# Tidying of the sync engine's load code (adjacency tile waits, the transposed-x loads) and the GpSimd row wait in the layer-norm step

A Trainium2 kernel in raw Bass, reviewed for correctness before it was run.

## The reference

~~~python
import numpy as np
import jax
import jax.numpy as jnp
def _softmax(x, axis=-1):
    return jax.nn.softmax(x, axis=axis)
def _gelu(x):
    return jax.nn.gelu(x, approximate=True)
def _silu(x):
    return jax.nn.silu(x)
def _sigmoid(x):
    return jax.nn.sigmoid(x)
def _layernorm(x, axis=-1, eps=1e-05):
    m = jnp.mean(x, axis=axis, keepdims=True)
    v = jnp.var(x, axis=axis, keepdims=True)
    return (x - m) / jnp.sqrt(v + eps)
def _scatter_add(tgt, idx, src, axis=0):
    return tgt.at[idx].add(src)
def _segment_sum(src, seg, n):
    return jax.ops.segment_sum(src, seg, n)
kernel_name = 'mk_adj_resnorm_d1_adj_r2_239278'
def setup_inputs(seed: int=0):
    np.random.seed(seed)
    _w = jnp.asarray
    def _rec_inputs():
        import jax
        import jax.numpy as jnp
        _gk = jax.random.key(seed)
        x = -0.0002928 + 1 * jax.random.normal(jax.random.fold_in(_gk, 1), (2048, 256), jnp.float32)
        _a = jax.random.bernoulli(jax.random.fold_in(_gk, 2), 0.00390625, (2048, 2048))
        _a = jnp.logical_or(_a, jnp.swapaxes(_a, -1, -2))
        _a = jnp.logical_or(_a, jnp.eye(2048, dtype=bool))
        _af = _a.astype(jnp.float32)
        _af = _af * jax.random.uniform(jax.random.fold_in(_gk, 3), (2048, 2048), jnp.float32, 0.05, 0.0541998)
        adj = _af
        return (x, adj)
    x, adj = _rec_inputs()
    def _L0_gnn_setup():
        import jax, jax.numpy as jnp
        import numpy as np
        import math
        N = 4096
        D_IN = 256
        D_H = 256
        def _layer(x, cooccur, wq, bq, wk, bk, wv, bv, scale):
            q = x @ wq.T + bq
            k = x @ wk.T + bk
            v = x @ wv.T + bv
            att = jax.nn.softmax(jnp.einsum('ac,bc->ab', q, k) * scale, axis=-1)
            att = att + cooccur
            return jax.nn.relu(att @ v)
        key = jax.random.key(seed)
        ks = jax.random.split(key, 18)
        s_in = 1.0 / math.sqrt(D_IN)
        s_h = 1.0 / math.sqrt(D_H)
        f32 = jnp.float32
        return {'x': jax.random.normal(ks[0], (N, D_IN), dtype=f32), 'cooccur': jax.random.normal(ks[1], (N, N), dtype=f32) * 0.01, 'wq0': jax.random.normal(ks[2], (D_H, D_IN), dtype=f32) * s_in, 'bq0': jnp.zeros((D_H,), dtype=f32), 'wk0': jax.random.normal(ks[3], (D_H, D_IN), dtype=f32) * s_in, 'bk0': jnp.zeros((D_H,), dtype=f32), 'wv0': jax.random.normal(ks[4], (D_H, D_IN), dtype=f32) * s_in, 'bv0': jnp.zeros((D_H,), dtype=f32), 'wres': jax.random.normal(ks[5], (D_H, D_IN), dtype=f32) * s_in, 'bres': jnp.zeros((D_H,), dtype=f32), 'wq1': jax.random.normal(ks[6], (D_H, D_H), dtype=f32) * s_h, 'bq1': jnp.zeros((D_H,), dtype=f32), 'wk1': jax.random.normal(ks[7], (D_H, D_H), dtype=f32) * s_h, 'bk1': jnp.zeros((D_H,), dtype=f32), 'wv1': jax.random.normal(ks[8], (D_H, D_H), dtype=f32) * s_h, 'bv1': jnp.zeros((D_H,), dtype=f32)}
    _L0_gnn_all = _L0_gnn_setup()
    _L0_gnn_in = {k: v for k, v in _L0_gnn_all.items() if k in ('wq0', 'bq0', 'wk0', 'bk0', 'wv0', 'bv0', 'wres', 'bres', 'wq1', 'bq1', 'wk1', 'bk1', 'wv1', 'bv1')}
    del _L0_gnn_all
    return {'x': x, 'adj': adj, 'L0_gnn_wq0': _L0_gnn_in['wq0'], 'L0_gnn_bq0': _L0_gnn_in['bq0'], 'L0_gnn_wk0': _L0_gnn_in['wk0'], 'L0_gnn_bk0': _L0_gnn_in['bk0'], 'L0_gnn_wv0': _L0_gnn_in['wv0'], 'L0_gnn_bv0': _L0_gnn_in['bv0'], 'L0_gnn_wres': _L0_gnn_in['wres'], 'L0_gnn_bres': _L0_gnn_in['bres'], 'L0_gnn_wq1': _L0_gnn_in['wq1'], 'L0_gnn_bq1': _L0_gnn_in['bq1'], 'L0_gnn_wk1': _L0_gnn_in['wk1'], 'L0_gnn_bk1': _L0_gnn_in['bk1'], 'L0_gnn_wv1': _L0_gnn_in['wv1'], 'L0_gnn_bv1': _L0_gnn_in['bv1']}
def reference(x, adj, L0_gnn_wq0, L0_gnn_bq0, L0_gnn_wk0, L0_gnn_bk0, L0_gnn_wv0, L0_gnn_bv0, L0_gnn_wres, L0_gnn_bres, L0_gnn_wq1, L0_gnn_bq1, L0_gnn_wk1, L0_gnn_bk1, L0_gnn_wv1, L0_gnn_bv1):
    import jax
    import jax.numpy as jnp
    def _L0_gnn_ref(x, cooccur, wq0, bq0, wk0, bk0, wv0, bv0, wres, bres, wq1, bq1, wk1, bk1, wv1, bv1):
        import jax, jax.numpy as jnp
        import numpy as np
        import math
        N = 4096
        D_IN = 256
        D_H = 256
        def _layer(x, cooccur, wq, bq, wk, bk, wv, bv, scale):
            q = x @ wq.T + bq
            k = x @ wk.T + bk
            v = x @ wv.T + bv
            att = jax.nn.softmax(jnp.einsum('ac,bc->ab', q, k) * scale, axis=-1)
            att = att + cooccur
            return jax.nn.relu(att @ v)
        scale = 1.0 / math.sqrt(D_H)
        x = _layer(x, cooccur, wq0, bq0, wk0, bk0, wv0, bv0, scale) + (x @ wres.T + bres)
        x = _layer(x, cooccur, wq1, bq1, wk1, bk1, wv1, bv1, scale) + x
        return x
    x = _layernorm(x + _L0_gnn_ref(x, adj, L0_gnn_wq0, L0_gnn_bq0, L0_gnn_wk0, L0_gnn_bk0, L0_gnn_wv0, L0_gnn_bv0, L0_gnn_wres, L0_gnn_bres, L0_gnn_wq1, L0_gnn_bq1, L0_gnn_wk1, L0_gnn_bk1, L0_gnn_wv1, L0_gnn_bv1), axis=-1)
    return x
_drawn_inputs = setup_inputs
def setup_inputs(seed=0):
    import zlib
    import numpy as np
    out = dict(_drawn_inputs(seed))
    spreads = {'L0_gnn_bq0': (0.0, 0.8),
     'L0_gnn_bk0': (0.0, 0.8),
     'L0_gnn_bv0': (0.0, 0.1),
     'L0_gnn_bres': (0.0, 0.1),
     'L0_gnn_bq1': (0.0, 0.8),
     'L0_gnn_bk1': (0.0, 0.8),
     'L0_gnn_bv1': (0.0, 0.1)}
    factors = {}
    for name, (base, spread) in spreads.items():
        noise = np.random.default_rng([zlib.crc32(name.encode()), seed]).standard_normal(out[name].shape)
        drawn = base * np.exp(spread * noise) if base else spread * noise
        out[name] = jnp.asarray(drawn.astype(out[name].dtype))
    for name, factor in factors.items():
        out[name] = (out[name] * factor).astype(out[name].dtype)
    return out
~~~

## The kernel before

This version passed the check below.

~~~python
from contextlib import ExitStack
import concourse.bass as bass
from concourse import mybir
from concourse.alu_op_type import AluOpType as ALU
F32 = mybir.dt.float32
F32R = mybir.dt.float32r
ACT = mybir.ActivationFunctionType
AX = mybir.AxisListType
P = 128
N = 2048
D = 256
CC = D // P
TILES = N // P
PAIRS = TILES // 2
PAIR = 2 * P
BANK = 512
ROUNDS = N // BANK
BLOCKS = BANK // P
LAYERS = 2
DMA = 16
EPS = 1e-5
Q_SCALE = D ** -0.5
NEXT_WEIGHTS = {3: 0, 4: 1, 5: 2}
NEXT_EARLY = {TILES: (0, 1), TILES + 1: (2,), TILES + 2: (3, 4, 5, 6, 7)}
LATE = ((0, 1), (2, 3, 4), (5, 6, 7))
LATE_X = [{p: (p,) for p in range(8)}, {2: (0,), 3: (1,), 4: (2,), 5: (3,), 6: (4, 5), 7: (6, 7)}]
PARTS = ((0, 0), (1, 0), (0, 1))
WK, WQ, WV, WRES = range(4)
def two_layer_attention(nc, x, xT, adj, weights, cols, rows, ident_in, out):
    with ExitStack() as ctx:
        def sb(name, shape, dt=F32):
            return ctx.enter_context(nc.sbuf_tensor(name, shape, dt))
        def sem(name):
            return ctx.enter_context(nc.semaphore(name))
        x_t = sb("x_t", [P, CC, N])
        q_all = sb("q_all", [P, CC, N])
        k_hl = sb("k_hl", [P, 2, CC, N], F32R)
        v_hl = sb("v_hl", [P, 2, TILES * D], F32R)
        x1 = sb("x1", [P, TILES * D])
        w_hl = sb("w_hl", [P, 2, 4, CC, D], F32R)
        mixT = sb("mixT", [P, 2, 2, TILES, P], F32R)
        x_hl = sb("x_hl", [P, 2, 2, CC, PAIR], F32R)
        probs = sb("probs", [P, N])
        mix = sb("mix", [P, 2, N])
        ident = sb("ident", [P, P])
        q_hl = sb("q_hl", [P, 2, 2, CC, P], F32R)
        x_row = sb("x_row", [P, 2, D])
        y = sb("y", [P, 2, D])
        y_norm = sb("y_norm", [P, 2, D])
        b_col = sb("b_col", [P, LAYERS, 2, CC])
        bq_scaled = sb("bq_scaled", [P, LAYERS, CC])
        b_row = sb("b_row", [P, 3, D])
        chunk_max = sb("chunk_max", [P, 2, ROUNDS])
        neg_max = sb("neg_max", [P, 2])
        row_sum = sb("row_sum", [P, 2])
        inv_sum = sb("inv_sum", [P, 2])
        stats = sb("stats", [P, 2, 6])
        mean_var = sb("mean_var", [P, 2, 2])
        var_eps = sb("var_eps", [P, 2])
        inv_std = sb("inv_std", [P, 2])
        minus_half = sb("minus_half", [P, 1])
        eps = sb("eps", [P, 1])
        v_sum = [y, y_norm, x_row]
        late_x = mixT.rearrange("p s h t a -> p (s h t a)").rearrange("p (h c n) -> p h c n", h=2, c=CC)
        w_raw = [[mix[:, 1, w * CC * D:(w + 1) * CC * D].rearrange("p (c n) -> p c n", c=CC) for w in range(4)],
                 [x_row[:], y_norm[:], x_row[:]]]
        psum = ctx.enter_context(nc.psum_tensor("psum", [P, 8, BANK], F32))
        scores_ps = psum[:, 0:ROUNDS, :]
        turned_ps = psum[:, ROUNDS:ROUNDS + 2, :]
        mixed_ps = psum[:, 6, 0:D]
        x1T_ps = psum[:, 7, 0:D]
        def early_ps(which, par):
            return psum[:, 2 * par + which, :]
        def late_ps(which, par):
            return psum[:, 4 + 2 * par + which, :]
        w_loaded = [sem(f"w_loaded{i}") for i in range(4)]
        b_loaded = sem("b_loaded")
        w_hi_done, w_lo_done = sem("w_hi_done"), sem("w_lo_done")
        bq_done = sem("bq_done")
        x_loaded = [sem(f"x_loaded{i}") for i in range(2)]
        x_hi_done, x_lo_done = sem("x_hi_done"), sem("x_lo_done")
        late_hi_done, late_lo_done = sem("late_hi_done"), sem("late_lo_done")
        q_made, k_made, v_made, r_made = (sem(f"{n}_made") for n in "qkvr")
        q_kept, k_hi_kept = sem("q_kept"), sem("k_hi_kept")
        k_lo_kept, v_summed, r_kept = sem("k_lo_kept"), sem("v_summed"), sem("r_kept")
        v_hi_kept, v_lo_kept = sem("v_hi_kept"), sem("v_lo_kept")
        q_hi_ready, q_lo_ready = sem("q_hi_ready"), sem("q_lo_ready")
        scored = sem("scored")
        chunk_maxed, maxed = sem("chunk_maxed"), sem("maxed")
        exped = sem("exped")
        inverted = sem("inverted")
        adj_loaded = [sem(f"adj_loaded{i}") for i in range(2)]
        combined = sem("combined")
        turned = sem("turned")
        mix_hi, mix_lo = sem("mix_hi"), sem("mix_lo")
        mixed = sem("mixed")
        y_ready = sem("y_ready")
        x1_kept = sem("x1_kept")
        x1_turned = sem("x1_turned")
        x1T_kept = sem("x1T_kept")
        row_loaded = [sem(f"row_loaded{i}") for i in range(2)]
        x_added = sem("x_added")
        stats_made, moments_made = sem("stats_made"), sem("moments_made")
        eps_added, std_made = sem("eps_added"), sem("std_made")
        consts_made = sem("consts_made")
        normed = sem("normed")
        stored = [sem(f"stored{i}") for i in range(2)]
        block = ctx.enter_context(nc.Block())
        def on(t):
            return {"tile": t < TILES, "previous": 1 <= t <= TILES,
                    "second": 2 <= t <= TILES + 1, "third": 3 <= t <= TILES + 2,
                    "next": 1 <= t < TILES - 1}
        def over_steps(eng, step):
            for t in range(6):
                step(t, t % 2, on(t))
            with eng.Fori(3, TILES // 2 - 1) as i:
                for par in range(2):
                    step(i * 2 + par, par, on(6))
            for t in range(TILES - 2, TILES + 3):
                step(t, t % 2, on(t))
        @block.sync
        def _(sp):
            xT_v = xT.rearrange("(c p) n -> p c n", p=P)
            def load_weight(layer, w):
                sp.dma_start(w_raw[layer][w], weights[layer][w].rearrange("(c p) n -> p c n", p=P))\
                    .then_inc(w_loaded[w], DMA)
            def load_adj(layer, t):
                if layer or t:
                    sp.wait_ge(turned, (layer * TILES + t - 1) * ROUNDS) if layer else sp.wait_ge(w_lo_done, 4)
                sp.dma_start(mix[:, t], adj[t * P:(t + 1) * P, :]).then_inc(adj_loaded[t], DMA)
            load_weight(0, WK)
            sp.dma_start(x_t[:, :, 0:PAIR], xT_v[:, :, 0:PAIR]).then_inc(x_loaded[0], DMA)
            load_weight(0, WQ)
            sp.dma_start(x_t[:, :, PAIR:2 * PAIR], xT_v[:, :, PAIR:2 * PAIR]).then_inc(x_loaded[1], DMA)
            load_weight(0, WV)
            load_weight(0, WRES)
            with sp.Fori(1, PAIRS // 2) as i:
                for par in range(2):
                    cols_ = bass.ds((i * 2 + par) * PAIR, PAIR)
                    sp.wait_ge(x_loaded[par], i * DMA)
                    sp.dma_start(x_t[:, :, cols_], xT_v[:, :, cols_]).then_inc(x_loaded[par], DMA)
            for layer in range(LAYERS):
                load_adj(layer, 0)
                load_adj(layer, 1)
                with sp.Fori(1, TILES // 2) as i:
                    for par in range(2):
                        t = i * 2 + par
                        sp.wait_ge(turned, (t + (layer * TILES - 1)) * ROUNDS)
                        sp.dma_start(mix[:, par], adj[bass.ds(t * P, P), :])\
                            .then_inc(adj_loaded[par], DMA)
        @block.gpsimd
        def _(pool):
            pool.dma_start(b_col[:], cols).then_inc(b_loaded, DMA)
            for i, b in enumerate(rows):
                pool.dma_start(b_row[:, i], b.partition_broadcast(P)).then_inc(b_loaded, DMA)
            pool.dma_start(ident[:], ident_in).then_inc(b_loaded, DMA)
            pool.memset(minus_half[:], -0.5).then_inc(consts_made, 1)
            pool.memset(eps[:], EPS).then_inc(consts_made, 1)
            def keep_v_lo(layer):
                for p in range(PAIRS):
                    pool.wait_ge(v_hi_kept, layer * PAIRS + p + 1)
                    at = slice(p * 2 * D, (p + 1) * 2 * D)
                    pool.tensor_tensor(v_hl[:, 1, at], v_sum[p % 3].rearrange("p h c -> p (h c)"),
                                       v_hl[:, 0, at].bitcast(F32), ALU.subtract).then_inc(v_lo_kept, 1)
            def keep_x1(t, par):
                pool.wait_ge(y_ready, t + 1)
                pool.tensor_copy(x1[:, bass.ds(t * D, D)], y[:, par]).then_inc(x1_kept, 1)
            def norm_step(t, par):
                if isinstance(t, int):
                    pool.wait_ge(row_loaded[par], DMA * (t // 2 + 1))
                else:
                    pool.wait_ge(row_loaded[par], (t + (2 - par)) * (DMA // 2))
                pool.tensor_tensor(x_row[:, par], x_row[:, par], x1[:, bass.ds(t * D, D)], ALU.add)\
                    .then_inc(x_added, 1)
                pool.wait_ge(moments_made, t + 1)
                pool.tensor_tensor(var_eps[:, par:par + 1], mean_var[:, par, 1:2], eps[:], ALU.add)\
                    .then_inc(eps_added, 1)
                pool.wait_ge(eps_added, t + 1)
                pool.tensor_tensor(inv_std[:, par:par + 1], var_eps[:, par:par + 1], minus_half[:],
                                   ALU.pow).then_inc(std_made, 1)
            keep_v_lo(0)
            with pool.Fori(0, TILES // 2) as i:
                for par in range(2):
                    keep_x1(i * 2 + par, par)
            keep_v_lo(1)
            pool.wait_ge(consts_made, 2)
            with pool.Fori(0, TILES // 2) as i:
                for par in range(2):
                    norm_step(i * 2 + par, par)
        @block.scalar
        def _(act):
            def load_next_weight(w):
                if w in (WK, WQ):
                    act.wait_ge(v_lo_kept, PAIRS)
                if w == WV:
                    act.wait_ge(w_lo_done, 4 + WK + 1)
                act.dma_start(w_raw[1][w], weights[1][w].rearrange("(c p) n -> p c n", p=P))\
                    .then_inc(w_loaded[w], DMA)
            def split_weight(layer, w):
                act.wait_ge(w_loaded[w], DMA * (layer + 1))
                nc.scalar.activation(w_hl[:, 0, w], w_raw[layer][w], ACT.Copy).then_inc(w_hi_done, 1)
            def split_x(layer, p):
                if p >= 2:
                    act.wait_ge(q_made, layer * PAIRS + p - 1)
                if layer == 0:
                    act.wait_ge(x_loaded[p % 2], (p // 2 + 1) * DMA)
                else:
                    act.wait_ge(x1T_kept, 2 * p + 2)
                nc.scalar.activation(x_hl[:, p % 2, 0], x_t[:, :, p * PAIR:(p + 1) * PAIR], ACT.Copy)\
                    .then_inc(x_hi_done, 1)
            def split_late_x(layer, p):
                at = slice(p * PAIR, (p + 1) * PAIR)
                if layer == 0:
                    act.wait_ge(x_loaded[p % 2], (p // 2 + 1) * DMA)
                else:
                    act.wait_ge(x1T_kept, 2 * p + 2)
                    act.wait_ge(mixed, TILES)
                nc.scalar.activation(late_x[:, 0, :, at], x_t[:, :, at], ACT.Copy).then_inc(late_hi_done, 1)
            def keep_early(layer, p):
                m = layer * PAIRS + p
                at = slice(p * PAIR, (p + 1) * PAIR)
                act.wait_ge(k_made, m + 1)
                for cc in range(CC):
                    ins = nc.scalar.activation(k_hl[:, 0, cc, at], early_ps(WK, p % 2)[:, cc * PAIR:(cc + 1) * PAIR],
                                               ACT.Identity, bias=b_col[:, layer, 1, cc:cc + 1])
                ins.then_inc(k_hi_kept, 1)
                act.wait_ge(q_made, m + 1)
                for cc in range(CC):
                    ins = nc.scalar.activation(q_all[:, cc, at], early_ps(WQ, p % 2)[:, cc * PAIR:(cc + 1) * PAIR],
                                               ACT.Identity, bias=bq_scaled[:, layer, cc:cc + 1], scale=Q_SCALE)
                ins.then_inc(q_kept, 1)
            def keep_late(layer, p):
                act.wait_ge(v_summed, layer * PAIRS + p + 1)
                nc.scalar.activation(v_hl[:, 0, p * 2 * D:(p + 1) * 2 * D],
                                     v_sum[p % 3].rearrange("p h c -> p (h c)"), ACT.Copy)\
                    .then_inc(v_hi_kept, 1)
            def split_q(layer, t, par):
                n = t + layer * TILES
                if not isinstance(t, int) or n >= 2:
                    act.wait_ge(scored, (n - 1) * ROUNDS)
                nc.scalar.activation(q_hl[:, par, 0], q_all[:, :, bass.ds(t * P, P)], ACT.Copy)\
                    .then_inc(q_hi_ready, 1)
            def mix_hi_round(layer, t, par, j):
                n = t + layer * TILES
                act.wait_ge(turned, n * ROUNDS + (j + 1))
                if not isinstance(t, int) or n >= 2:
                    if j == 0:
                        act.wait_ge(mixed, n - 1)
                nc.scalar.activation(mixT[:, par, 0, BLOCKS * j:BLOCKS * (j + 1), :],
                                     turned_ps[:, j % 2, :].rearrange("p (k a) -> p k a", a=P),
                                     ACT.Copy).then_inc(mix_hi, 1)
            def step(layer, t, par, on):
                n = t + layer * TILES
                if layer == 1 and (not isinstance(t, int) or t >= 4):
                    store(t - 4, par)
                first = isinstance(t, int) and t < 2
                if first and on["next"]:
                    split_q(layer, t + 1, 1 - par)
                if isinstance(t, int) and t == 2:
                    if layer == 1:
                        act.wait_ge(v_lo_kept, LAYERS * PAIRS)
                        load_row(0, 0)
                    for j in range(ROUNDS):
                        mix_hi_round(layer, 0, 0, j)
                if layer == 0 and isinstance(t, int) and t == 2:
                    load_next_weight(WK)
                    load_next_weight(WQ)
                if layer == 0 and isinstance(t, int) and t == 4:
                    load_next_weight(WV)
                if on["previous"] and not first:
                    mix_hi_round(layer, t - 1, 1 - par, 0)
                if on["tile"]:
                    act.wait_ge(maxed, n + 1)
                    if not isinstance(t, int) or n >= 1:
                        act.wait_ge(combined, n * ROUNDS)
                    nc.scalar.activation(probs[:], scores_ps.rearrange("p j n -> p (j n)"), ACT.Exp,
                                         bias=neg_max[:, par:par + 1], scale=1.0,
                                         accum_out=row_sum[:, par:par + 1]).then_inc(exped, 1)
                if first:
                    for p in LATE[t + 1]:
                        keep_late(layer, p)
                if on["next"] and not first:
                    split_q(layer, t + 1, 1 - par)
                if on["previous"] and not first:
                    mix_hi_round(layer, t - 1, 1 - par, 1)
                if layer == 0 and isinstance(t, int) and t == TILES + 2:
                    early(1, (3,))
                if layer == 0 and on["third"]:
                    act.wait_ge(x1_turned, t - 2)
                    nc.scalar.activation(x_t[:, :, bass.ds((t - 3) * P, P)],
                                         x1T_ps.rearrange("p (c a) -> p c a", c=CC), ACT.Copy)\
                        .then_inc(x1T_kept, 1)
                if on["previous"] and not first:
                    mix_hi_round(layer, t - 1, 1 - par, 2)
                    mix_hi_round(layer, t - 1, 1 - par, 3)
                    if layer == 1:
                        load_row(t - 1, 1 - par)
                if layer == 0 and isinstance(t, int) and t in NEXT_WEIGHTS:
                    split_weight(1, NEXT_WEIGHTS[t])
                if layer == 0 and isinstance(t, int) and t == TILES - 2:
                    split_x(1, 0)
                    split_x(1, 1)
                if layer == 0 and isinstance(t, int) and t in NEXT_EARLY:
                    early(1, [p for p in NEXT_EARLY[t] if p != 3])
            def load_row(t, par):
                if not isinstance(t, int) or t >= 2:
                    act.wait_ge(y_ready, t + (TILES - 1))
                act.dma_start(x_row[:, par], x[bass.ds(t * P, P), :]).then_inc(row_loaded[par], DMA)
            def store(t, par):
                act.wait_ge(normed, t + 1)
                act.dma_start(out[bass.ds(t * P, P), :], y_norm[:, par]).then_inc(stored[par], DMA)
            def early(layer, pairs):
                for p in pairs:
                    if p == 0 and layer == 0:
                        split_x(layer, 0)
                        split_weight(0, WQ)
                        split_x(layer, 1)
                        split_weight(0, WV)
                        split_weight(0, WRES)
                        act.wait_ge(b_loaded, 5 * DMA)
                        act.wait_ge(bq_done, 1)
                    if p == PAIRS - 1:
                        split_q(layer, 0, 0)
                        split_q(layer, 1, 1)
                    keep_early(layer, p)
                    if p + 2 < PAIRS:
                        split_x(layer, p + 2)
                    for late in LATE_X[layer].get(p, ()):
                        split_late_x(layer, late)
            split_weight(0, WK)
            early(0, range(PAIRS))
            for layer in range(LAYERS):
                for p in LATE[0]:
                    keep_late(layer, p)
                over_steps(act, lambda t, par, on, layer=layer: step(layer, t, par, on))
            for t in range(TILES - 1, TILES):
                store(t, t % 2)
            for par in range(2):
                act.wait_ge(stored[par], DMA * (TILES // 2))
        @block.vector
        def _(dve):
            def split_weight(layer, w):
                dve.wait_ge(w_hi_done, 4 * layer + w + 1)
                nc.vector.tensor_tensor(w_hl[:, 1, w], w_raw[layer][w], w_hl[:, 0, w].bitcast(F32),
                                        ALU.subtract).then_inc(w_lo_done, 1)
            def split_x(layer, p):
                dve.wait_ge(x_hi_done, layer * PAIRS + p + 1)
                nc.vector.tensor_tensor(x_hl[:, p % 2, 1], x_t[:, :, p * PAIR:(p + 1) * PAIR],
                                        x_hl[:, p % 2, 0].bitcast(F32), ALU.subtract).then_inc(x_lo_done, 1)
            def split_late_x(layer, p):
                at = slice(p * PAIR, (p + 1) * PAIR)
                dve.wait_ge(late_hi_done, layer * PAIRS + p + 1)
                nc.vector.tensor_tensor(late_x[:, 1, :, at], x_t[:, :, at], late_x[:, 0, :, at].bitcast(F32),
                                        ALU.subtract).then_inc(late_lo_done, 1)
            def keep_early(layer, p):
                at = slice(p * PAIR, (p + 1) * PAIR)
                dve.wait_ge(k_hi_kept, layer * PAIRS + p + 1)
                for cc in range(CC):
                    ins = nc.vector.scalar_tensor_tensor(
                        k_hl[:, 1, cc, at], early_ps(WK, p % 2)[:, cc * PAIR:(cc + 1) * PAIR],
                        b_col[:, layer, 1, cc:cc + 1], k_hl[:, 0, cc, at].bitcast(F32),
                        ALU.add, ALU.subtract)
                ins.then_inc(k_lo_kept, 1)
            def keep_late(layer, p):
                m = layer * PAIRS + p
                dve.wait_ge(v_made, m + 1)
                if p >= 3:
                    dve.wait_ge(v_lo_kept, m - 2)
                if layer == 1 and p == 0:
                    dve.wait_ge(x1_kept, TILES)
                for h in range(2):
                    ins = nc.vector.tensor_tensor(v_sum[p % 3][:, h], late_ps(1, p % 2)[:, h * D:(h + 1) * D],
                                                  b_row[:, 2 * layer], ALU.add)
                ins.then_inc(v_summed, 1)
                if layer == 0:
                    for h in range(2):
                        ins = nc.vector.tensor_tensor(x1[:, (2 * p + h) * D:(2 * p + h + 1) * D],
                                                      late_ps(0, p % 2)[:, h * D:(h + 1) * D],
                                                      b_row[:, 1], ALU.add)
                    ins.then_inc(r_kept, 1)
            def early(layer, pairs):
                for p in pairs:
                    if p == 0 and layer == 0:
                        split_x(layer, 0)
                        split_weight(0, WQ)
                        split_x(layer, 1)
                        split_weight(0, WV)
                        split_weight(0, WRES)
                        dve.wait_ge(b_loaded, 5 * DMA)
                        nc.vector.tensor_scalar(bq_scaled[:], b_col[:, :, 0, :], Q_SCALE, None, ALU.mult)\
                            .then_inc(bq_done, 1)
                    if p == PAIRS - 1:
                        split_q(layer, 0, 0)
                        split_q(layer, 1, 1)
                    keep_early(layer, p)
                    if p + 2 < PAIRS:
                        split_x(layer, p + 2)
                    for late in LATE_X[layer].get(p, ()):
                        split_late_x(layer, late)
            def split_q(layer, t, par):
                n = t + layer * TILES
                dve.wait_ge(q_hi_ready, n + 1)
                nc.vector.tensor_tensor(q_hl[:, par, 1], q_all[:, :, bass.ds(t * P, P)],
                                        q_hl[:, par, 0].bitcast(F32), ALU.subtract).then_inc(q_lo_ready, 1)
            def max_chunk(n, par, j):
                dve.wait_ge(scored, n * ROUNDS + (j + 1))
                nc.vector.reduce_max(chunk_max[:, par, j:j + 1], scores_ps[:, j, :], AX.X)\
                    .then_inc(chunk_maxed, 1)
            def invert(n, par):
                dve.wait_ge(exped, n + 1)
                nc.vector.reciprocal(inv_sum[:, par:par + 1], row_sum[:, par:par + 1]).then_inc(inverted, 1)
            def combine(n, par, j):
                if j == 0:
                    dve.wait_ge(inverted, n + 1)
                    if isinstance(n, int):
                        dve.wait_ge(adj_loaded[par], DMA * (n // 2 + 1))
                    else:
                        dve.wait_ge(adj_loaded[par], (n + (2 - par)) * (DMA // 2))
                at = slice(j * BANK, (j + 1) * BANK)
                nc.vector.scalar_tensor_tensor(mix[:, par, at], probs[:, at], inv_sum[:, par:par + 1],
                                               mix[:, par, at], ALU.mult, ALU.add).then_inc(combined, 1)
            def mix_lo_round(n, par, j):
                dve.wait_ge(mix_hi, n * ROUNDS + (j + 1))
                nc.vector.tensor_tensor(mixT[:, par, 1, BLOCKS * j:BLOCKS * (j + 1), :],
                                        turned_ps[:, j % 2, :].rearrange("p (k a) -> p k a", a=P),
                                        mixT[:, par, 0, BLOCKS * j:BLOCKS * (j + 1), :].bitcast(F32),
                                        ALU.subtract).then_inc(mix_lo, 1)
            def add_residual(layer, t, par):
                n = t + layer * TILES
                dve.wait_ge(mixed, n + 1)
                if layer == 0 and (not isinstance(t, int) or t >= 2):
                    dve.wait_ge(x1_kept, t - 1)
                    dve.wait_ge(x1_turned, t - 1)
                if layer == 1 and (not isinstance(t, int) or t >= 2):
                    dve.wait_ge(normed, t - 1)
                if layer == 1:
                    dve.wait_ge(x_added, t + 1)
                residual = x_row[:, par] if layer else x1[:, bass.ds(t * D, D)]
                nc.vector.scalar_tensor_tensor(y[:, par], mixed_ps, 0.0, residual, ALU.max, ALU.add)\
                    .then_inc(y_ready, 1)
            def statistics(t, par):
                dve.wait_ge(y_ready, t + (TILES + 1))
                nc.vector.bn_stats(stats[:, par], y[:, par]).then_inc(stats_made, 1)
            def moments(t, par):
                nc.vector.bn_aggr(mean_var[:, par], stats[:, par]).then_inc(moments_made, 1)
            def normalize(t, par):
                dve.wait_ge(std_made, t + 1)
                if isinstance(t, int):
                    if t >= 2:
                        dve.wait_ge(stored[par], DMA * (t // 2))
                else:
                    dve.wait_ge(stored[par], (t - par) * (DMA // 2))
                nc.vector.tensor_scalar(y_norm[:, par], y[:, par], mean_var[:, par, 0:1],
                                        inv_std[:, par:par + 1], ALU.subtract, ALU.mult).then_inc(normed, 1)
            def step(layer, t, par, on):
                n = t + layer * TILES
                first = isinstance(t, int) and t < 2
                tail = isinstance(t, int) and t >= TILES
                if tail and t == TILES:
                    add_residual(layer, t - 3, 1 - par)
                for j in range(ROUNDS):
                    if on["previous"] and j < 2:
                        combine(n - 1, 1 - par, 2 + j)
                    if on["third"] and not tail and j == 2:
                        add_residual(layer, t - 3, 1 - par)
                    if on["tile"]:
                        max_chunk(n, par, j)
                    if j == ROUNDS - 1 and on["tile"]:
                        dve.wait_ge(chunk_maxed, (n + 1) * ROUNDS)
                        nc.vector.tensor_reduce(neg_max[:, par:par + 1], chunk_max[:, par], AX.X, ALU.max,
                                                negate=True).then_inc(maxed, 1)
                    if isinstance(t, int) and t == 2:
                        mix_lo_round(n - 2, par, j)
                if first and on["next"]:
                    split_q(layer, t + 1, 1 - par)
                if first:
                    for p in LATE[t + 1]:
                        keep_late(layer, p)
                if on["previous"] and not first:
                    mix_lo_round(n - 1, 1 - par, 0)
                if layer == 1 and on["third"]:
                    statistics(t - 3, 1 - par)
                    dve.wait_ge(stats_made, t - 2)
                if on["previous"] and not first:
                    mix_lo_round(n - 1, 1 - par, 1)
                if layer == 1 and on["third"]:
                    moments(t - 3, 1 - par)
                if on["next"] and not first:
                    split_q(layer, t + 1, 1 - par)
                if on["tile"]:
                    invert(n, par)
                    combine(n, par, 0)
                if on["previous"] and not first:
                    mix_lo_round(n - 1, 1 - par, 2)
                if on["tile"]:
                    combine(n, par, 1)
                if on["previous"] and not first:
                    mix_lo_round(n - 1, 1 - par, 3)
                if layer == 1 and on["third"]:
                    normalize(t - 3, 1 - par)
                if tail and t < TILES + 2:
                    add_residual(layer, t - 2, par)
                if layer == 0 and isinstance(t, int) and t in NEXT_WEIGHTS:
                    split_weight(1, NEXT_WEIGHTS[t])
                if layer == 0 and isinstance(t, int) and t == TILES - 2:
                    split_x(1, 0)
                    split_x(1, 1)
                if layer == 0 and isinstance(t, int) and t in NEXT_EARLY:
                    early(1, NEXT_EARLY[t])
            split_weight(0, WK)
            early(0, range(PAIRS))
            for layer in range(LAYERS):
                for p in LATE[0]:
                    keep_late(layer, p)
                over_steps(dve, lambda t, par, on, layer=layer: step(layer, t, par, on))
        @block.tensor
        def _(pe):
            def feature_major(bank, w, par):
                for cc in range(CC):
                    for i, (a, b) in enumerate(PARTS):
                        for dc in range(CC):
                            ins = nc.tensor.matmul(bank[:, cc * PAIR:(cc + 1) * PAIR],
                                                   w_hl[:, a, w, dc, cc * P:(cc + 1) * P],
                                                   x_hl[:, par, b, dc, :],
                                                   start=(i == 0 and dc == 0), stop=(i == 2 and dc == CC - 1))
                return ins
            def row_major(bank, w, p):
                for h in range(2):
                    for i, (a, b) in enumerate(PARTS):
                        for dc in range(CC):
                            ins = nc.tensor.matmul(bank[:, h * D:(h + 1) * D],
                                                   late_x[:, a, dc, (2 * p + h) * P:(2 * p + h + 1) * P],
                                                   w_hl[:, b, w, dc, :],
                                                   start=(i == 0 and dc == 0), stop=(i == 2 and dc == CC - 1))
                return ins
            def make_early(layer, p, par):
                m = p + layer * PAIRS
                looped = not isinstance(p, int)
                pe.wait_ge(x_lo_done, m + 1)
                if looped or p >= 2:
                    pe.wait_ge(k_lo_kept, m - 1)
                feature_major(early_ps(WK, par), WK, par).then_inc(k_made, 1)
                if looped or p >= 2:
                    pe.wait_ge(q_kept, m - 1)
                if layer == 0 and not looped and p == 0:
                    pe.wait_ge(w_lo_done, 2)
                feature_major(early_ps(WQ, par), WQ, par).then_inc(q_made, 1)
            def make_late(layer, p):
                m = p + layer * PAIRS
                pe.wait_ge(late_lo_done, m + 1)
                if p >= 2:
                    pe.wait_ge(v_summed, m - 1)
                    if layer == 0:
                        pe.wait_ge(r_kept, m - 1)
                if layer == 0:
                    row_major(late_ps(0, p % 2), WRES, p)
                row_major(late_ps(1, p % 2), WV, p).then_inc(v_made, 1)
            def scores(layer, t, par, after_bank=None):
                n = t + layer * TILES
                pe.wait_ge(q_lo_ready, n + 1)
                if isinstance(t, int) and t == 0:
                    pe.wait_ge(q_kept, PAIRS * (layer + 1))
                    pe.wait_ge(k_lo_kept, PAIRS * (layer + 1))
                else:
                    pe.wait_ge(exped, n)
                for j in range(ROUNDS):
                    for i, (a, b) in enumerate(PARTS):
                        for cc in range(CC):
                            ins = nc.tensor.matmul(scores_ps[:, j, :], q_hl[:, par, a, cc, :],
                                                   k_hl[:, b, cc, j * BANK:(j + 1) * BANK],
                                                   start=(i == 0 and cc == 0), stop=(i == 2 and cc == CC - 1))
                    ins.then_inc(scored, 1)
                    if after_bank:
                        after_bank(j)
            def turn_round(n, par, j):
                pe.wait_ge(combined, n * ROUNDS + (j + 1))
                if isinstance(n, int) and n % TILES == 0 and j < 2:
                    pe.wait_ge(v_summed, (n // TILES + 1) * PAIRS)
                    pe.wait_ge(r_kept, PAIRS)
                if not isinstance(n, int) or n * ROUNDS + j >= 2:
                    pe.wait_ge(mix_lo, n * ROUNDS + (j - 1))
                for k in range(BLOCKS):
                    at = (BLOCKS * j + k) * P
                    ins = nc.tensor.transpose(turned_ps[:, j % 2, k * P:(k + 1) * P],
                                              mix[:, par, at:at + P], ident[:])
                ins.then_inc(turned, 1)
            def mix_round(n, par, j):
                pe.wait_ge(mix_lo, n * ROUNDS + (j + 1))
                if j == 0 and isinstance(n, int) and n % TILES == 0:
                    pe.wait_ge(v_lo_kept, (n // TILES + 1) * PAIRS)
                if j == 0 and (not isinstance(n, int) or n >= 1):
                    pe.wait_ge(y_ready, n)
                for bt in range(BLOCKS * j, BLOCKS * (j + 1)):
                    for i, (a, b) in enumerate(PARTS):
                        ins = nc.tensor.matmul(mixed_ps, mixT[:, par, a, bt, :],
                                               v_hl[:, b, bt * D:(bt + 1) * D],
                                               start=(bt == 0 and i == 0), stop=(bt == TILES - 1 and i == 2))
                if j == ROUNDS - 1:
                    ins.then_inc(mixed, 1)
            def turn_x1(t, par):
                pe.wait_ge(y_ready, t + 1)
                if not isinstance(t, int) or t >= 1:
                    pe.wait_ge(x1T_kept, t)
                for cc in range(CC):
                    ins = nc.tensor.transpose(x1T_ps[:, cc * P:(cc + 1) * P],
                                              y[:, par, cc * P:(cc + 1) * P], ident[:])
                ins.then_inc(x1_turned, 1)
            def step(layer, t, par, on):
                n = t + layer * TILES
                if isinstance(t, int) and t == 0:
                    if layer == 1:
                        pe.wait_ge(w_lo_done, 7)
                    for p in LATE[0]:
                        make_late(layer, p)
                if isinstance(t, int) and t == 2:
                    scores(layer, t, par, lambda j: turn_round(n - 2, par, j))
                elif on["tile"]:
                    scores(layer, t, par)
                if isinstance(t, int) and t < 2:
                    for p in LATE[t + 1]:
                        make_late(layer, p)
                    return
                tail = isinstance(t, int) and t >= TILES
                if layer == 0 and on["third"] and not tail:
                    turn_x1(t - 3, 1 - par)
                for j in range(ROUNDS):
                    if on["previous"]:
                        turn_round(n - 1, 1 - par, j)
                    if on["second"]:
                        mix_round(n - 2, par, j)
                if layer == 0 and tail and t == TILES + 2:
                    make_early(1, 3, 1)
                if layer == 0 and tail:
                    turn_x1(t - 3, 1 - par)
                if layer == 0 and isinstance(t, int) and t in NEXT_EARLY:
                    if t == TILES:
                        pe.wait_ge(exped, TILES)
                        pe.wait_ge(w_lo_done, 6)
                    for p in NEXT_EARLY[t]:
                        if p != 3:
                            make_early(1, p, p % 2)
            pe.wait_ge(w_lo_done, 1)
            make_early(0, 0, 0)
            make_early(0, 1, 1)
            with pe.Fori(1, PAIRS // 2) as i:
                for par in range(2):
                    make_early(0, i * 2 + par, par)
            pe.wait_ge(b_loaded, 5 * DMA)
            pe.wait_ge(w_lo_done, 4)
            for layer in range(LAYERS):
                over_steps(pe, lambda t, par, on, layer=layer: step(layer, t, par, on))
def kernel(**inputs):
    import numpy as np
    import concourse.bacc as bacc
    from concourse.bass_utils import run_bass_kernel_spmd
    nc = bacc.Bacc("TRN2", target_bir_lowering=False, num_devices=1)
    arrays = {}
    def dram(name, a):
        a = np.ascontiguousarray(a)
        arrays[name] = a
        return nc.dram_tensor(name, a.shape, mybir.dt.from_np(a.dtype), kind="ExternalInput").ap()
    w = {k[len("L0_gnn_"):]: np.asarray(v) for k, v in inputs.items() if k.startswith("L0_gnn_")}
    x = np.asarray(inputs["x"])
    x_ap = dram("x_rows", x)
    xT_ap = dram("x_columns", x.T)
    adj_ap = dram("adj", np.asarray(inputs["adj"]))
    weights = [[dram(f"{name}T", w[name].T) for name in names]
               for names in (("wk0", "wq0", "wv0", "wres"), ("wk1", "wq1", "wv1"))]
    cols = dram("bias_columns", np.stack([[w[f"b{n}{layer}"].reshape(D // P, P) for n in "qk"]
                                          for layer in range(LAYERS)]).transpose(3, 0, 1, 2))
    rows = [dram(name, w[name]) for name in ("bv0", "bres", "bv1")]
    ident = dram("identity", np.eye(P, dtype=np.float32))
    out = nc.dram_tensor("out", (N, D), F32, kind="ExternalOutput").ap()
    two_layer_attention(nc, x_ap, xT_ap, adj_ap, weights, cols, rows, ident, out)
    return run_bass_kernel_spmd(nc, [arrays], core_ids=[0]).results[0]["out"]
~~~

## The change

The edit aims to make the load and wait code easier to read without changing what the kernel does. The nested condition in `load_adj` becomes one branch per case: layer 1 waits for the earlier transposes, and the second tile of layer 0 waits until the raw weights staged in that half of `mix` have been split. A slice variable gets a clearer name. `norm_step` keeps only the wait expression for a loop index, since it is called only from inside a `Fori`.

~~~diff
--- before.py
+++ after.py
@@ -124,10 +124,12 @@
             def load_weight(layer, w):
                 sp.dma_start(w_raw[layer][w], weights[layer][w].rearrange("(c p) n -> p c n", p=P))\
                     .then_inc(w_loaded[w], DMA)
             def load_adj(layer, t):
-                if layer or t:
-                    sp.wait_ge(turned, (layer * TILES + t - 1) * ROUNDS) if layer else sp.wait_ge(w_lo_done, 4)
+                if layer == 1:
+                    sp.wait_ge(turned, (TILES + t - 1) * ROUNDS)
+                elif t == 1:
+                    sp.wait_ge(w_lo_done, 4)
                 sp.dma_start(mix[:, t], adj[t * P:(t + 1) * P, :]).then_inc(adj_loaded[t], DMA)
             load_weight(0, WK)
             sp.dma_start(x_t[:, :, 0:PAIR], xT_v[:, :, 0:PAIR]).then_inc(x_loaded[0], DMA)
             load_weight(0, WQ)
@@ -135,11 +137,11 @@
             load_weight(0, WV)
             load_weight(0, WRES)
             with sp.Fori(1, PAIRS // 2) as i:
                 for par in range(2):
-                    cols_ = bass.ds((i * 2 + par) * PAIR, PAIR)
+                    columns = bass.ds((i * 2 + par) * PAIR, PAIR)
                     sp.wait_ge(x_loaded[par], i * DMA)
-                    sp.dma_start(x_t[:, :, cols_], xT_v[:, :, cols_]).then_inc(x_loaded[par], DMA)
+                    sp.dma_start(x_t[:, :, columns], xT_v[:, :, columns]).then_inc(x_loaded[par], DMA)
             for layer in range(LAYERS):
                 load_adj(layer, 0)
                 load_adj(layer, 1)
                 with sp.Fori(1, TILES // 2) as i:
@@ -165,12 +167,9 @@
             def keep_x1(t, par):
                 pool.wait_ge(y_ready, t + 1)
                 pool.tensor_copy(x1[:, bass.ds(t * D, D)], y[:, par]).then_inc(x1_kept, 1)
             def norm_step(t, par):
-                if isinstance(t, int):
-                    pool.wait_ge(row_loaded[par], DMA * (t // 2 + 1))
-                else:
-                    pool.wait_ge(row_loaded[par], (t + (2 - par)) * (DMA // 2))
+                pool.wait_ge(row_loaded[par], (t + (2 - par)) * (DMA // 2))
                 pool.tensor_tensor(x_row[:, par], x_row[:, par], x1[:, bass.ds(t * D, D)], ALU.add)\
                     .then_inc(x_added, 1)
                 pool.wait_ge(moments_made, t + 1)
                 pool.tensor_tensor(var_eps[:, par:par + 1], mean_var[:, par, 1:2], eps[:], ALU.add)\
~~~

## The check

The check is the build for the chip, then a run in the instruction-level simulator with its race detector on. The run must end, and the outputs must be finite and agree with the reference within bounds. The ways it can end:

A. it passes
B. a data race: two accesses to the same memory (SBUF, PSUM or DRAM) that nothing orders, a PSUM bank conflict among them
C. a semaphore race: a wait that different increments can meet, or an increment or clear that is not ordered with a wait and can change what the wait sees
D. deadlock or hang: instructions wait on each other for ever, whether the build finds the cycle, the simulator stops, or the run times out
E. NaN or inf turns up in an output or on the way
F. wrong values: finite, but they differ from the reference by more than the check allows
G. a read of memory that was never written or still holds another tile's data, or an access out of bounds
H. the build refuses the kernel: no space, an operand or instruction that the hardware rules do not allow, or a check of the builder such as low-precision accumulation
I. the chip stops the program with an error

## The review, before the run

**`load_adj`, all four calls.** `layer` and `t` are Python ints, each 0 or 1.
- (0,0): the old guard `if layer or t` was false, so there was no wait. The new code takes neither branch.
- (0,1): the old code waited `w_lo_done` at 4. The new `elif t == 1` does the same.
- (1,0): old `(layer * TILES + t - 1) * ROUNDS` is 60, and the new expression gives 60.
- (1,1): both give 64.

The emitted waits are identical.

**Are those waits sufficient?** In layer 0, `mix[:, 1]` holds the four raw weights: 4 × 512 columns fill all 2048. DVE's `split_weight` waits on `w_hi_done` and increments `w_lo_done` after its own read, so 4 means that both ACT and DVE have finished with all four. `mix[:, 0]` has no earlier user, so (0,0) needs no wait.

In layer 1, 60 covers the transposes of tiles 0 to 14, and tile 14 is the last reader of half 0. A count of 64 covers tile 15 and half 1. The loop wait `(t + (layer * TILES - 1)) * ROUNDS` is untouched: 4 at t=2 of layer 0 and 68 at t=2 of layer 1. Both are right for the tile two earlier.

**`adj_loaded`.** Each parity has one DMA in flight. The next load waits for the transposes of the previous tile in that half. Those follow `combine`, which already waited for the full count. Nothing here changed.

**Transposed-x loads.** `cols_` becomes `columns` at its definition and at both uses in the `dma_start`. The new name does not collide with the parameter `cols` that GpSimd loads into `b_col`. The wait `i * DMA` for i=1..3 still allows one load in flight per parity, and each semaphore ends at 64.

**`norm_step`.** This place deserves the least trust, because a branch was deleted. The only call is in `with pool.Fori(0, TILES // 2) as i`, with `i * 2 + par`. That is a loop expression and never an int, so the deleted branch was dead.

The surviving wait `(t + (2 - par)) * (DMA // 2)` with t = 2i+par gives (2i+2)·8 = 16(i+1). That is 16, 32, up to 128. Even a Python int would give the same numbers.

Supply: `load_row(0, 0)` at step 2, then `load_row(t - 1, 1 - par)` for t = 2..16, makes 16 rows. Each parity gets eight, so the final count is 128 and the last wait is met.

**`x_row` reuse.** `load_row` for t ≥ 2 waits `y_ready` at t+15, which is layer 1's tile t-2. That residual add is the last read of the slot. It waited on `x_added`, which waited on `row_loaded`, so two DMAs never share a semaphore in flight. The first two row loads follow the `v_lo_kept` wait at 16, after `x_row` has served as `v_sum[2]` and as raw weight space.

**Rest of `norm_step`.** The `moments_made` and `eps_added` waits are unchanged. So is the order of the GpSimd stream: `keep_v_lo`, `keep_x1`, `keep_v_lo`, then `norm_step`.

**Other concerns.** No shape, dtype, PSUM bank, matmul flag or address changes. SBUF and semaphore allocations are the same. No name that is still used has been removed. Numerics are those of the version that passed.

Every emitted instruction appears the same as before, so the earlier pass should carry over. What remains is only something that the earlier run met by luck.

Chances: A 97%, B 0.6%, C 0.6%, D 0.6%, E 0.1%, F 0.4%, G 0.2%, H 0.4%, I 0.1%.

Forecast: A

## The result

The version passed the check.

## Which parts matter

Each of these was run through the same check:

- the change without its part at lines 128 to 129 (from `if layer or t:`) of the kernel before: passed the check
- the change without its part at lines 139 to 141 (from `cols_ = bass.ds((i * 2 + par) * PAIR, PAIR)`) of the kernel before: passed the check
- the change without its part at lines 169 to 172 (from `if isinstance(t, int):`) of the kernel before: passed the check

## Why

The change passes because, by reading, it emits the same waits and DMAs as the version that had passed. No dump of the instruction streams is printed, so that sameness rests on the code.

**Adjacency waits.** `load_adj` is called with Python ints only, `layer` in 0..1 and `t` in 0..1, so four cases cover it.
- (0,0): there is no wait in either form. `mix[:, 0]` has no earlier user.
- (0,1): both forms wait for `w_lo_done` at 4. `mix[:, 1]` holds the four raw layer-0 weights. DVE's `split_weight` waits on `w_hi_done` and signals after its own read, so 4 means that both readers have finished.
- (1,0): `(TILES + t - 1) * ROUNDS` is 60, so tiles 0 to 14 are transposed. Tile 14 was the last user of half 0.
- (1,1): the value is 64, which covers tile 15 and half 1.

Two slips here would have cost something; neither was run.
- Losing the `elif t == 1` wait would let the adjacency DMA overwrite raw weights that ACT or DVE still has to read.
- Dropping the `- 1` would make (1,1) wait for 68, which needs all four `turn_round` calls of tile 16. In DVE's order, `combine(n, par, 0)` for tile 17 stands in the `t == 1` step, ahead of tile 16's `mix_lo_round(n - 2, par, j)` in the `t == 2` step. That `combine` would wait for the adjacency load that SP holds back until 68. PE's third `turn_round` of tile 16 waits for `mix_lo` at 65, which only the later `mix_lo_round` gives. The three would wait in a ring.

**Row wait in `norm_step`.** The only call is `norm_step(i * 2 + par, par)` inside `pool.Fori(0, TILES // 2)`. The kept line `pool.wait_ge(row_loaded[par], (t + (2 - par)) * (DMA // 2))` gives 8·(2i+2), so 16, 32, up to 128. The deleted int form gives 16·(i+1), the same values, so nothing depends on whether the index counts as an int.

On the supply side, `load_row(0, 0)` and then `load_row(t - 1, 1 - par)` for t = 2..16 make eight loads per parity, ending at 128. Writing `1 - par` for `2 - par` would ask for 8 on the first trip. The DMA page of the Trainium skill says that only the full 16 means that all data has landed, so GpSimd could then add to a row still arriving (not run).

**Reuse of `x_row`.** For t ≥ 2, `load_row` waits for `y_ready` at t+15. That is layer 1's tile t-2, whose residual add is the slot's last reader. The first two loads come after `act.wait_ge(v_lo_kept, LAYERS * PAIRS)`.

**Renamed slice.** `columns` replaces `cols_` at its definition and at both uses, and `cols` remains the separate function parameter.

**The runs.** The full change passed, and so did each version with one of its three parts left out. This agrees with each part being neutral, and no single part was needed for the other two to pass. The runs do not show that any of these waits is necessary, because none of them weakened one.

## On a chip

No run on a chip is shown. By the code, the change adds no new risk there, since its waits and transfers read the same as before. Whether the kernel's ordering of engines on shared PSUM banks holds at real speed is left open; the PSUM page of the Trainium skill says that a collision ends with status 1004 and is not arbitrated.

## The review in hindsight

The forecast was right. Two steps decided it: listing all four `load_adj` calls with their values (none, 4, 60, 64), and evaluating the surviving wait as "(2i+2)·8 = 16(i+1)", which equals the deleted form. The review also noted that even a Python int gives the same numbers, so its case did not hang on the branch being dead. It went on to check that the waits are sufficient and that the supply of row loads reaches 128, so it did not lean only on sameness with the earlier version. No real flaw stands out.

## What to carry to other kernels

When a condition around a semaphore wait is rewritten, list every call with its real arguments and compare the wait value that each form emits. When a branch is deleted, find every caller, then evaluate the kept expression over all trips and match it against the total number of increments. For a wait on a DMA, check that the value is the full 16 per transfer, because a partial count does not tell that the data has landed. Runs with one part left out that all pass agree with neutral edits, but they do not show that the untouched waits are needed.
